# A change to a kernel

A Trainium2 kernel in raw Bass. Each change is traced through the code before it is run; then its result is given, and at the end why.

## The inputs

From the reference program:

~~~python
kernel_name = 'mk_xattn_seq_d2_seqx_r2_369d7a'
~~~

The reference program's inputs, by name, type and shape:

~~~text
x: float32 [32, 256, 512]
ctx_512: float32 [32, 256, 256]
fside_BxSxS_0: float32 [32, 256, 256]
L0_xattn_a_ln1_g: float32 [512]
L0_xattn_a_ln1_b: float32 [512]
L0_xattn_a_ln2_g: float32 [256]
L0_xattn_a_ln2_b: float32 [256]
L0_xattn_a_Wq: float32 [512, 512]
L0_xattn_a_bq: float32 [512]
L0_xattn_a_Wk: float32 [256, 512]
L0_xattn_a_bk: float32 [512]
L0_xattn_a_Wv: float32 [256, 512]
L0_xattn_a_bv: float32 [512]
L0_xattn_a_Wo: float32 [512, 512]
L0_xattn_a_bo: float32 [512]
L0_xattn_v_ln1_g: float32 [512]
L0_xattn_v_ln1_b: float32 [512]
L0_xattn_v_ln2_g: float32 [256]
L0_xattn_v_ln2_b: float32 [256]
L0_xattn_v_Wq: float32 [512, 512]
L0_xattn_v_bq: float32 [512]
L0_xattn_v_Wk: float32 [256, 512]
L0_xattn_v_bk: float32 [512]
L0_xattn_v_Wv: float32 [256, 512]
L0_xattn_v_bv: float32 [512]
L0_xattn_v_Wo: float32 [512, 512]
L0_xattn_v_bo: float32 [512]
L0_xattn_ln_g: float32 [512]
L0_xattn_ln_b: float32 [512]
L0_xattn_fc_W: float32 [512, 512]
L0_xattn_fc_b: float32 [512]
L1_xattn_Wq: float32 [512, 512]
L1_xattn_bq: float32 [512]
L1_xattn_Wk: float32 [256, 512]
L1_xattn_bk: float32 [512]
L1_xattn_Wv: float32 [256, 512]
L1_xattn_bv: float32 [512]
L1_xattn_Wo: float32 [512, 512]
L1_xattn_bo: float32 [512]
~~~

## The kernel

This version passes the check below. Parts that the changes do not touch are left out, as marked.

~~~python
from contextlib import ExitStack
import concourse.bass as bass
from concourse import mybir
F32 = mybir.dt.float32
F32R = mybir.dt.float32r
ALU = mybir.AluOpType
ACT = mybir.ActivationFunctionType
AX = mybir.AxisListType
P = 128
EPS = 1e-5
HI, LO = 0, 1
VECTORS = [(f"{k}_{name}", width) for k in ("a", "v")
           for name, width in (("g1", 512), ("g2", 256), ("bq", 512), ("bk", 512), ("bv", 512))]
VECTORS += [("1_bq", 512), ("1_bk", 512), ("1_bv", 512), ("ln_g", 512), ("ln_b", 512)]
ROWS = [("a_b1", 512), ("a_b2", 256), ("a_g1", 512), ("a_g2", 256), ("v_b1", 512), ("v_b2", 256), ("v_g1", 512),
        ("v_g2", 256), ("a_bo", 512), ("v_bo", 512), ("fc_b", 512), ("1_bo", 512)]
def build_kernel(nc, x, ctx, ctxT, fside, vectors, rows, weights, fc_W, out):
    B, L, D = x.shape
    K, C = ctx.shape[1:]
    E = weights["a"]["Wo"].shape[0]
    NT, NK, ND, NC, NE = L // P, K // P, D // P, C // P, E // P
    SCALE = float(E) ** -0.5
    ATT = ("a", "v", "1")
# ... lines 24 to 29 left out
    with ExitStack() as stack:
        def sb(name, shape, dt=F32, on=stack):
            return on.enter_context(nc.sbuf_tensor("t_" + name, shape, dt))
        def sem(name):
            return stack.enter_context(nc.semaphore(name))
        M = {k: sb(f"M_{k}", [P, 2, ND, C], F32R) for k in ATT}
# ... lines 36 to 40 left out
        bias_attn = sb("bias_attn", [P, D])
        bias_fc = sb("bias_fc", [P, D])
        bias_1 = sb("bias_1", [P, D])
        ident = sb("ident", [P, P])
        banks = [stack.enter_context(nc.psum_tensor(f"bank{j}", [P, 512], F32)) for j in range(8)]
        x_in, x_hat = (sb(n, [P, NT, D]) for n in ("x_in", "x_hat"))
        ctx_in, fside_in, ctx1_in, a_hat, v_hat = (
            sb(n, [P, NK, C]) for n in ("ctx_in", "fside_in", "ctx1_in", "a_hat", "v_hat"))
        ctxT1_in = sb("ctxT1_in", [P, NC, K])
        xT = sb("xT", [P, 2, ND, L], F32R)
        kT = {k: sb(f"kT_{k}", [P, 2, NC, K], F32R) for k in "av"}
        o_hat = sb("o_hat", [P, NT, D])
        shift, top, total, exp_bias, row_sum, inverse = (
            {k: sb(f"{n}_{k}", [P, NT]) for k in "av1"}
            for n in ("shift", "top", "total", "exp_bias", "row_sum", "inverse"))
        NS = 3 * 2
        stats, moments = sb("stats", [P, NS, 6]), sb("moments", [P, NS, 2])
        var, rstd, neg_mean, offset = (sb(n, [P, NS]) for n in ("var", "rstd", "neg_mean", "offset"))
        o_stats, o_moments = sb("o_stats", [P, NT, 6]), sb("o_moments", [P, NT, 2])
        o_var, o_rstd, o_neg_mean, o_offset = (sb(n, [P, NT]) for n in ("o_var", "o_rstd", "o_neg_mean", "o_offset"))
        power = sb("power", [P, NS])
        ones = sb("ones", [P, P])
        cols = sb("cols", [P, n_columns])
        kb, vb, qb = ({k: sb(f"{n}_{k}", [P, NE]) for k in ("a", "v")} for n in ("kb", "vb", "qb"))
        qk = {k: sb(f"qk_{k}", [P, 1]) for k in ATT}
        with ExitStack() as folding:
            row = {n: sb(f"row_{n}", [P, width], on=folding) for n, width in ROWS
                   if n[2:] in ("b1", "b2", "g2") or n == "v_bo"}
            raw = [dict(WqT=sb(f"WqT{j}", [P, NE, D], on=folding), WkT=sb(f"WkT{j}", [P, NE, C], on=folding),
                        WvT=sb(f"WvT{j}", [P, NE, C], on=folding), Wo=sb(f"Wo{j}", [P, NE, D], on=folding))
                   for j in range(2)]
            raw_fc = sb("raw_fc", [P, ND, D], on=folding)
            M_full = sb("M_full", [P, ND, C], on=folding)
            O_full = sb("O_full", [P, NC, D], on=folding)
            terms = sb("terms", [P, NE, 256], on=folding)
            u_part, row_part, row_term = (sb(n, [P, D], on=folding) for n in ("u_part", "row_part", "row_term"))
            m_part, m_term = (sb(n, [P, C], on=folding) for n in ("m_part", "m_term"))
        x_bias, o, y = (sb(n, [P, NT, D]) for n in ("x_bias", "o", "y"))
        oT, yT = (sb(n, [P, 2, ND, L], F32R) for n in ("oT", "yT"))
        kT["1"] = sb("kT_1", [P, 2, NC, K], F32R)
        rows_split, qT, pT, cT = ({k: sb(f"{n}_{k}", [P, 2, 2, 256], F32R) for k in "av1"}
                                  for n in ("rows", "qT", "pT", "cT"))
        probs = {k: sb(f"probs_{k}", [P, NT, K]) for k in "av1"}
        A0, A1, A2, F0, F1, F2, N0, N1 = banks
        names = """
            x_loaded ctx_loaded fside_loaded ctx1_loaded ctxT1_loaded out0_stored out1_stored
            q_a_done q_v_done q_1_done s_a_done s_v_done s_1_done pT_a_done pT_v_done pT_1_done
            c_a_done c_v_done c_1_done xT0_done xT1_done oT0_done oT1_done yT0_done yT1_done
# ... lines 89 to 100 left out
        """.split()
        names += [f"qk_weights_{k}" for k in ATT] + [f"vo_weights_{k}" for k in ATT]
        names += """
            columns_loaded rows_a_loaded rows_v_loaded biases_loaded fc_loaded ident_ready ones_ready
            G_done H_done u_done m_done row_done kb_ready qb_half qb_ready vb_ready qk_ready
            u_step row_added M_scaled M_high M_split O_scaled O_high O_split
            u_copied m_copied row_copied row_step m_step fc_high fc_split
        """.split()
        s = {n: sem(n) for n in names}
        def column(name, j=None):
            at, width = vector_at[name]
            return cols[:, at:at + width] if j is None else cols[:, at + j:at + j + 1]
        def kbias(k):
            return kb[k] if k in kb else column(k + "_bk")
        def qbias(k):
            return qb[k] if k in qb else column(k + "_bq")
        def vbias(k):
            return vb[k] if k in vb else column(k + "_bv")
        G_bank, H_bank, u_bank, small_bank, row_bank = banks[0:2], banks[2:4], banks[4], banks[5], banks[6]
        x_rows = x.rearrange("b (t p) d -> b p t d", p=P)
        ctx_rows = ctx.rearrange("b (t p) d -> b p t d", p=P)
        ctxT_rows = ctxT.rearrange("b (t p) d -> b p t d", p=P)
        fside_rows = fside.rearrange("b (t p) d -> b p t d", p=P)
        out_rows = out.rearrange("b (t p) d -> b p t d", p=P)
        STEPS = 2 * (NE - 1)
        block = stack.enter_context(nc.Block())
        HEAD = [(-1, "N"), (0, "NA"), (1, "NAF")]
        TAIL = [(B - 1, "AFZ"), (B, "FZ"), (B + 1, "Z")]
        def whole_program(engine, fold, iteration):
            fold(0, "a")
            fold(1, "v")
            iteration(*HEAD[0])
            fold(2, "1")
            fold(3, "fc")
            for i, stages in HEAD[1:]:
                iteration(i, stages)
            with engine.Fori(2, B - 1) as i:
                iteration(i, "NAFZ")
            for i, stages in TAIL:
                iteration(i, stages)
        @block.sync
        def _(sp):
            def load_weights(n, k, names, sem_name):
                for name in names:
                    sp.dma_start(raw[n % 2][name][:, :, :],
                                 weights[k][name].rearrange("(c p) n -> p c n", p=P)).then_inc(s[sem_name], 16)
            def spread_row(target, name, sem_name):
                sp.dma_start(target[:, :], rows[name].partition_broadcast(P)).then_inc(s[sem_name], 16)
            def fold(n, k):
                if n == 0:
                    sp.dma_start(cols[:, :], vectors).then_inc(s["columns_loaded"], 16)
                if n < 2:
                    load_weights(n, k, ("WqT", "WkT"), "qk_weights_" + k)
                    for name in ("b2", "b1", "g2"):
                        spread_row(row[f"{k}_{name}"], f"{k}_{name}", f"rows_{k}_loaded")
                    spread_row(u[k], k + "_g1", f"rows_{k}_loaded")
                    load_weights(n, k, ("WvT", "Wo"), "vo_weights_" + k)
                if n == 1:
                    for target, name in ((bias_attn, "a_bo"), (row["v_bo"], "v_bo"), (bias_1, "1_bo"), (bias_fc, "fc_b")):
                        spread_row(target, name, "biases_loaded")
                    sp.dma_start(raw_fc[:, :, :], fc_W.rearrange("(c p) n -> p c n", p=P)).then_inc(s["fc_loaded"], 16)
                if n == 2:
                    sp.wait_ge(s["G_done"], 1)
                    sp.wait_ge(s["u_step"], NE)
                    sp.wait_ge(s["m_step"], STEPS)
                    load_weights(n, k, ("WqT", "WkT"), "qk_weights_1")
                    sp.wait_ge(s["H_done"], 1)
                    sp.wait_ge(s["row_step"], STEPS)
                    load_weights(n, k, ("WvT", "Wo"), "vo_weights_1")
            def iteration(i, stages):
                n, a, f, z = i + 1, i, i - 1, i - 2
                if "F" in stages:
                    sp.wait_ge(s["rows_1_split"], f)
                    sp.dma_start(ctx1_in[:, :, :], ctx_rows[f]).then_inc(s["ctx1_loaded"], 16)
                    sp.wait_ge(s["kT_1_split"], f)
                    sp.dma_start(ctxT1_in[:, :, :], ctxT_rows[f]).then_inc(s["ctxT1_loaded"], 16)
                if "N" in stages:
                    sp.wait_ge(s["a_hat_ready"], n)
                    sp.dma_start(ctx_in[:, :, :], ctx_rows[n]).then_inc(s["ctx_loaded"], 16)
                    sp.wait_ge(s["v_hat_ready"], n)
                    sp.dma_start(fside_in[:, :, :], fside_rows[n]).then_inc(s["fside_loaded"], 16)
                    sp.wait_ge(s["x_bias_ready"], n)
                    sp.dma_start(x_in[:, :, :], x_rows[n]).then_inc(s["x_loaded"], 16)
                if "Z" in stages:
                    sp.wait_ge(s["z0_ready"], z + 1)
                    sp.dma_start(out_rows[z, :, 0], y[:, 0, :]).then_inc(s["out0_stored"], 16)
                    sp.wait_ge(s["z1_ready"], z + 1)
                    sp.dma_start(out_rows[z, :, 1], y[:, 1, :]).then_inc(s["out1_stored"], 16)
# ... lines 189 to 192 left out
        def _(pe):
            def product3(out, left, right, chunks):
                passes = [(h, g) for h, g in ((HI, HI), (HI, LO), (LO, HI))]
                for c in range(chunks):
                    for h, g in passes:
                        mm = pe.matmul(out, left(h, c), right(g, c), start=c == 0 and (h, g) == (HI, HI),
                                       stop=c == chunks - 1 and (h, g) == (LO, HI))
                return mm
            def project(bank, k, source):
                for j in range(NC):
                    mm = product3(bank[:, j * L:(j + 1) * L], lambda h, c: M[k][:, h, c, j * P:(j + 1) * P],
                                  lambda g, c: source[:, g, c, :], ND)
                return mm
            def scores(bank, k):
                for t in range(NT):
                    mm = product3(bank[:, t * K:(t + 1) * K], lambda h, c: qT[k][:, h, c, t * P:(t + 1) * P],
                                  lambda g, c: kT[k][:, g, c, :], NC)
                return mm
            def turn(bank, blocks):
                for j, b in enumerate(blocks):
                    mm = pe.transpose(bank[:, j * P:(j + 1) * P], b, ident[:, :])
                return mm
            def turned_probs(k):
                return [probs[k][:, t, c * P:(c + 1) * P] for c in range(NK) for t in range(NT)]
            def mix(bank, k):
                for j in range(NC):
                    mm = product3(bank[:, j * L:(j + 1) * L], lambda h, c: rows_split[k][:, h, c, j * P:(j + 1) * P],
                                  lambda g, c: pT[k][:, g, c, :], NK)
                return mm
            def turned(tile, half):
                return [tile[:, t, c * P:(c + 1) * P] for c in (2 * half, 2 * half + 1) for t in range(NT)]
            def attention_out(bank, t):
                for k in "av":
                    for c in range(NC):
                        for h, g in ((HI, HI), (HI, LO), (LO, HI)):
                            mm = pe.matmul(bank[:, :], cT[k][:, h, c, t * P:(t + 1) * P], Wvo[k][:, g, c, :],
                                           start=k == "a" and c == 0 and (h, g) == (HI, HI),
                                           stop=k == "v" and c == NC - 1 and (h, g) == (LO, HI))
                return mm
            def iteration(i, stages):
# ... lines 233 to 267 left out
                if "F" in stages:
                    pe.wait_ge(s["oT0_split"], f + 1)
                    pe.wait_ge(s["oT1_split"], f + 1)
                    product3(F2[:, :], lambda h, c: oT[:, h, c, 0:P],
                             lambda g, c: Wfc[:, g, c, :], ND).then_inc(s["fc0_done"], 1)
                    product3(F0[:, :], lambda h, c: oT[:, h, c, P:2 * P],
                             lambda g, c: Wfc[:, g, c, :], ND).then_inc(s["fc1_done"], 1)
                if "A" in stages:
                    pe.wait_ge(s["probs_a"], a + 1)
                    turn(A1, turned_probs("a")).then_inc(s["pT_a_done"], 1)
                    pe.wait_ge(s["probs_v"], a + 1)
                    turn(A2, turned_probs("v")).then_inc(s["pT_v_done"], 1)
                if "N" in stages:
                    pe.wait_ge(s["ident_ready"], 2)
                    pe.wait_ge(s["x_hat_ready"], n + 1)
                    if "Z" in stages:
                        pe.wait_ge(s["z0_ready"], z + 1)
                        pe.wait_ge(s["z1_ready"], z + 1)
                    turn(N0, turned(x_hat, 0)).then_inc(s["xT0_done"], 1)
                    turn(N1, turned(x_hat, 1)).then_inc(s["xT1_done"], 1)
                if "F" in stages:
                    pe.wait_ge(s["y1_ready"], f + 1)
# ... lines 290 to 298 left out
                if "F" in stages:
                    pe.wait_ge(s["yT0_split"], f + 1)
                    pe.wait_ge(s["yT1_split"], f + 1)
                    project(F0, "1", yT).then_inc(s["q_1_done"], 1)
                if "A" in stages:
                    pe.wait_ge(s["c_a_split"], a + 1)
                    pe.wait_ge(s["c_v_split"], a + 1)
                    attention_out(A2, 0).then_inc(s["attn0_done"], 1)
                if "F" in stages:
                    pe.wait_ge(s["q_1_split"], f + 1)
                    pe.wait_ge(s["kT_1_split"], f + 1)
                    scores(F1, "1").then_inc(s["s_1_done"], 1)
                if "A" in stages:
                    attention_out(A1, 1).then_inc(s["attn1_done"], 1)
                if "N" in stages:
                    pe.wait_ge(s["a_hat_ready"], n + 1)
                    pe.wait_ge(s["xT0_split"], n + 1)
                    turn(N0, [a_hat[:, t, c * P:(c + 1) * P] for c in range(NC) for t in range(NK)]).then_inc(s["kT_a_done"], 1)
                    pe.wait_ge(s["v_hat_ready"], n + 1)
                    pe.wait_ge(s["xT1_split"], n + 1)
                    turn(N1, [v_hat[:, t, c * P:(c + 1) * P] for c in range(NC) for t in range(NK)]).then_inc(s["kT_v_done"], 1)
                if "F" in stages:
                    pe.wait_ge(s["probs_1"], f + 1)
                    turn(F2, turned_probs("1")).then_inc(s["pT_1_done"], 1)
            def fold(n, k):
                def whole(out, left, right):
                    for e in range(NE):
                        mm = pe.matmul(out, left(e), right(e), start=e == 0, stop=e == NE - 1)
                    return mm
                if k == "fc":
                    pe.wait_ge(s["row_copied"], 2)
                    pe.wait_ge(s["row_step"], 4 * STEPS)
                    pe.matmul(row_bank[:, :], ones[:, :], row_part[:, :], start=True, stop=True).then_inc(s["row_done"], 1)
                    pe.wait_ge(s["fc_split"], 1)
                    pe.wait_ge(s["M_split"], 3)
                    pe.wait_ge(s["O_split"], 3)
                    pe.wait_ge(s["m_copied"], 3)
                    pe.wait_ge(s["u_copied"], 3)
                    pe.wait_ge(s["row_copied"], 3)
                    return
                w = raw[n % 2]
                pe.wait_ge(s["qk_weights_" + k], 32)
                pe.wait_ge(s["M_split"], n)
                for i in range(ND):
                    mm = whole(G_bank[i // 2][:, (i % 2) * C:(i % 2 + 1) * C],
                               lambda e: w["WqT"][:, e, i * P:(i + 1) * P], lambda e: w["WkT"][:, e, :])
                mm.then_inc(s["G_done"], 1)
                pe.wait_ge(s["vo_weights_" + k], 32)
                pe.wait_ge(s["O_scaled"], n)
                for j in range(NC):
                    mm = whole(H_bank[j][:, :], lambda e: w["WvT"][:, e, j * P:(j + 1) * P], lambda e: w["Wo"][:, e, :])
                mm.then_inc(s["H_done"], 1)
                pe.wait_ge(s["ones_ready"], 1)
                pe.wait_ge(s["u_step"], NE * (n + 1))
                pe.wait_ge(s["u_copied"], n)
                pe.matmul(u_bank[:, :], ones[:, :], u_part[:, :], start=True, stop=True).then_inc(s["u_done"], 1)
                pe.wait_ge(s["m_step"], (n + 1) * STEPS)
                pe.wait_ge(s["qk_ready"], n + 1)
                pe.wait_ge(s["m_copied"], n)
                pe.matmul(small_bank[:, NC:NC + 1], ones[:, :], qk[k][:, :], start=True, stop=True)
                for j in range(NC):
                    mm = pe.matmul(small_bank[:, j:j + 1], m_part[:, j * P:(j + 1) * P], ones[:, 0:1], start=True, stop=True)
                mm.then_inc(s["m_done"], 1)
                pe.wait_ge(s["row_step"], (n + 1) * STEPS)
                if k == "1":
                    pe.wait_ge(s["row_copied"], 1)
                pe.matmul(row_bank[:, :], ones[:, :], row_part[:, :], start=k != "v", stop=k != "a").then_inc(s["row_done"], 1)
            whole_program(pe, fold, iteration)
        def halves(tile, part, half):
            return tile[:, part, 2 * half:2 * half + 2, :].rearrange("p c l -> p (c l)")
        def flat(tile, part):
            return tile[:, part, :, :].rearrange("p c l -> p (c l)")
        @block.scalar
        def _(act):
            def high(target, bank, name, count):
                act.wait_ge(s[name + "_done"], count)
                act.copy(target, bank[:, :]).then_inc(s[name + "_high"], 1)
            def high_q(k, bank, count):
                act.wait_ge(s[f"q_{k}_done"], count)
                act.activation(qT[k][:, HI, 0, :], bank[:, 0:L], ACT.Identity, bias=m[k][:, 0:1])
                act.activation(qT[k][:, HI, 1, :], bank[:, L:2 * L], ACT.Identity,
                               bias=m[k][:, 1:2]).then_inc(s[f"q_{k}_high"], 1)
            def exponentials(k, bank, count):
                act.wait_ge(s["bias_" + k], count)
                for t in range(NT):
                    ins = act.activation(probs[k][:, t, :], bank[:, t * K:(t + 1) * K], ACT.Exp, scale=SCALE,
                                         bias=exp_bias[k][:, t:t + 1], accum_out=row_sum[k][:, t:t + 1])
                ins.then_inc(s["exp_" + k], 1)
            def iteration(i, stages):
                n, a, f, z = i + 1, i, i - 1, i - 2
                if "A" in stages:
                    high_q("a", A0, a + 1)
                if "F" in stages:
                    act.wait_ge(s["o_offset_ready"], f + 1)
                    for t in range(NT):
                        ins = act.activation(o_hat[:, t, :], o[:, t, :], ACT.Identity, bias=o_offset[:, t:t + 1],
                                             scale=o_rstd[:, t:t + 1])
                    ins.then_inc(s["o_hat_ready"], 1)
                if "Z" in stages:
                    high(flat(cT["1"], HI), F0, "c_1", z + 1)
                if "A" in stages:
                    act.wait_ge(s["a_hat_ready"], a + 1)
                    act.wait_ge(s["c_a_done"], a)
                    act.copy(flat(rows_split["a"], HI), a_hat[:, :, :].rearrange("p c l -> p (c l)")).then_inc(s["rows_a_high"], 1)
                    act.wait_ge(s["v_hat_ready"], a + 1)
                    act.wait_ge(s["c_v_done"], a)
                    act.copy(flat(rows_split["v"], HI), v_hat[:, :, :].rearrange("p c l -> p (c l)")).then_inc(s["rows_v_high"], 1)
                    high_q("v", A1, a + 1)
                if "F" in stages:
                    high(halves(oT, HI, 0), F1, "oT0", f + 1)
                    high(halves(oT, HI, 1), F2, "oT1", f + 1)
                    act.wait_ge(s["ctx1_loaded"], 16 * (f + 1))
                    act.wait_ge(s["c_1_done"], f)
                    act.copy(flat(rows_split["1"], HI), ctx1_in[:, :, :].rearrange("p c l -> p (c l)")).then_inc(s["rows_1_high"], 1)
                if "A" in stages:
                    exponentials("a", A2, a + 1)
                    exponentials("v", A0, a + 1)
                if "F" in stages:
                    act.wait_ge(s["ctxT1_loaded"], 16 * (f + 1))
                    act.wait_ge(s["s_1_done"], f)
                    act.copy(flat(kT["1"], HI), ctxT1_in[:, :, :].rearrange("p c l -> p (c l)")).then_inc(s["kT_1_high"], 1)
                if "A" in stages:
                    high(flat(pT["a"], HI), A1, "pT_a", a + 1)
                    high(flat(pT["v"], HI), A2, "pT_v", a + 1)
                if "N" in stages:
                    high(halves(xT, HI, 0), N0, "xT0", n + 1)
                    high(halves(xT, HI, 1), N1, "xT1", n + 1)
                if "F" in stages:
                    high(halves(yT, HI, 0), F1, "yT0", f + 1)
                    high(halves(yT, HI, 1), F2, "yT1", f + 1)
                if "A" in stages:
                    high(flat(cT["a"], HI), A0, "c_a", a + 1)
                    high(flat(cT["v"], HI), A1, "c_v", a + 1)
                if "F" in stages:
                    high_q("1", F0, f + 1)
                    exponentials("1", F1, f + 1)
                if "N" in stages:
                    high(flat(kT["a"], HI), N0, "kT_a", n + 1)
                    high(flat(kT["v"], HI), N1, "kT_v", n + 1)
                if "F" in stages:
                    high(flat(pT["1"], HI), F2, "pT_1", f + 1)
            def fold(n, k):
                if k == "fc":
                    act.wait_ge(s["fc_loaded"], 16)
                    for j in range(ND):
                        ins = act.activation(Wfc[:, HI, j, :], raw_fc[:, j, :], ACT.Identity, scale=column("ln_g", j))
                    ins.then_inc(s["fc_high"], 1)
                    return
                if k == "1":
                    act.wait_ge(s["G_done"], n + 1)
                    for j in range(2):
                        ins = act.copy(halves(M[k], HI, j), G_bank[j][:, :])
                    ins.then_inc(s["M_high"], 1)
                else:
                    act.wait_ge(s["M_scaled"], n + 1)
                    act.copy(flat(M[k], HI), M_full[:, :, :].rearrange("p c l -> p (c l)")).then_inc(s["M_high"], 1)
                act.wait_ge(s["H_done"], n + 1)
                act.wait_ge(s["O_split"], n)
                for j in range(NC):
                    if k == "1":
                        ins = act.copy(O_full[:, j, :], H_bank[j][:, :])
                    else:
                        ins = act.activation(O_full[:, j, :], H_bank[j][:, :], ACT.Identity, scale=column(k + "_g2", j))
                ins.then_inc(s["O_scaled"], 1)
                act.wait_ge(s["O_scaled"], n + 1)
                act.copy(flat(Wvo[k], HI), O_full[:, :, :].rearrange("p c l -> p (c l)")).then_inc(s["O_high"], 1)
            whole_program(act, fold, iteration)
        @block.vector
        def _(dve):
            def low(target, source, high, name, count):
                dve.wait_ge(s[name + "_high"], count)
                dve.tensor_tensor(target, source, high, ALU.subtract).then_inc(s[name + "_split"], 1)
            def low_q(k, bank, count):
                dve.wait_ge(s[f"q_{k}_high"], count)
                for j in range(NC):
                    ins = dve.scalar_tensor_tensor(out=qT[k][:, LO, j, :], in0=bank[:, j * L:(j + 1) * L],
                                                   scalar=m[k][:, j:j + 1], in1=qT[k][:, HI, j, :],
                                                   op0=ALU.add, op1=ALU.subtract)
                ins.then_inc(s[f"q_{k}_split"], 1)
            def softmax_bias(k, bank, count):
                dve.wait_ge(s[f"s_{k}_done"], count)
                dve.tensor_reduce(top[k][:, :], bank[:, :].rearrange("p (t l) -> p t l", t=NT), AX.X,
                                  ALU.max).then_inc(s["top_" + k], 1)
                dve.wait_ge(s["top_" + k], 2 * count - 1)
                dve.scalar_tensor_tensor(out=total[k][:, :], in0=top[k][:, :], scalar=SCALE, in1=shift[k][:, :],
                                         op0=ALU.mult, op1=ALU.add).then_inc(s["top_" + k], 1)
                dve.wait_ge(s["top_" + k], 2 * count)
                dve.tensor_tensor(exp_bias[k][:, :], shift[k][:, :], total[k][:, :],
                                  ALU.subtract).then_inc(s["bias_" + k], 1)
# ... lines 488 to 494 left out
            def add_shift(k, source):
                for t in range(NT):
                    ins = dve.tensor_tensor_reduce(o_hat[:, t, :], source[:, t, :], u[k][:, :], SCALE, u0[k][:, 0:1],
                                                   ALU.mult, ALU.add, shift[k][:, t:t + 1])
                return ins
            def iteration(i, stages):
# ... lines 501 to 522 left out
                if "Z" in stages:
                    dve.wait_ge(s["y_bias_ready"], z + 1)
                    dve.wait_ge(s["z0_done"], z + 1)
                    dve.tensor_tensor(y[:, 0, :], N0[:, :], y[:, 0, :], ALU.add).then_inc(s["z0_ready"], 1)
                if "N" in stages:
                    dve.wait_ge(s["stats_ready"], 1)
# ... lines 529 to 533 left out
                if "N" in stages:
                    dve.wait_ge(s["moments_ready"], n + 1)
                    dve.tensor_scalar(neg_mean[:, :], moments[:, :, 0], -1.0, None, ALU.mult)
                    dve.tensor_scalar(var[:, :], moments[:, :, 1], EPS, None, ALU.add).then_inc(s["var_ready"], 1)
                if "Z" in stages:
                    dve.wait_ge(s["z1_done"], z + 1)
                    dve.tensor_tensor(y[:, 1, :], N1[:, :], y[:, 1, :], ALU.add).then_inc(s["z1_ready"], 1)
                if "A" in stages:
                    softmax_bias("a", A2, a + 1)
# ... lines 543 to 545 left out
                if "F" in stages:
                    dve.wait_ge(s["o_bias_ready"], f + 1)
                    dve.wait_ge(s["fc0_done"], f + 1)
                    dve.wait_ge(s["out0_stored"], 16 * f)
                    dve.tensor_tensor(y[:, 0, :], F2[:, :], o[:, 0, :], ALU.add)
                if "N" in stages:
                    dve.wait_ge(s["x_hat_ready"], n + 1)
                    if "F" in stages:
                        dve.wait_ge(s["shift_1"], f)
                    add_shift("a", x_hat).then_inc(s["shift_a"], 1)
                if "F" in stages:
                    dve.wait_ge(s["fc1_done"], f + 1)
                    dve.wait_ge(s["out1_stored"], 16 * f)
                    dve.tensor_tensor(y[:, 1, :], F0[:, :], o[:, 1, :], ALU.add).then_inc(s["y1_ready"], 1)
                if "A" in stages:
                    low(flat(pT["a"], LO), A1[:, :], flat(pT["a"], HI), "pT_a", a + 1)
                    low(flat(pT["v"], LO), A2[:, :], flat(pT["v"], HI), "pT_v", a + 1)
                if "N" in stages:
                    low(halves(xT, LO, 0), N0[:, :], halves(xT, HI, 0), "xT0", n + 1)
                    low(halves(xT, LO, 1), N1[:, :], halves(xT, HI, 1), "xT1", n + 1)
                if "F" in stages:
                    low(halves(yT, LO, 0), F1[:, :], halves(yT, HI, 0), "yT0", f + 1)
                    low(halves(yT, LO, 1), F2[:, :], halves(yT, HI, 1), "yT1", f + 1)
                if "N" in stages:
                    dve.wait_ge(s["shift_a"], n + 1)
                    add_shift("v", x_hat).then_inc(s["shift_v"], 1)
                if "A" in stages:
# ... lines 573 to 580 left out
                if "A" in stages:
                    dve.wait_ge(s["x_bias_ready"], a + 1)
                    dve.wait_ge(s["attn0_done"], a + 1)
                    dve.tensor_tensor(o[:, 0, :], A2[:, :], x_bias[:, 0, :], ALU.add).then_inc(s["o0_ready"], 1)
                if "F" in stages:
                    dve.wait_ge(s["shift_1"], f + 1)
# ... lines 587 to 592 left out
                if "A" in stages:
                    dve.wait_ge(s["attn1_done"], a + 1)
                    dve.tensor_tensor(o[:, 1, :], A1[:, :], x_bias[:, 1, :], ALU.add).then_inc(s["o1_ready"], 1)
                    dve.wait_ge(s["o1_ready"], a + 1)
                    dve.bn_stats(o_stats[:, 1, :], o[:, 1, :]).then_inc(s["o_stats_ready"], 1)
                    dve.wait_ge(s["o_stats_ready"], 1)
                    dve.wait_ge(s["o_stats_ready"], a + 1)
                    for t in range(NT):
                        ins = dve.bn_aggr(o_moments[:, t, :], o_stats[:, t, :])
                    ins.then_inc(s["o_moments_ready"], 1)
                    dve.wait_ge(s["o_moments_ready"], a + 1)
                    dve.tensor_scalar(o_neg_mean[:, :], o_moments[:, :, 0], -1.0, None, ALU.mult)
                    dve.tensor_scalar(o_var[:, :], o_moments[:, :, 1], EPS, None, ALU.add).then_inc(s["o_var_ready"], 1)
                if "F" in stages:
                    low(flat(pT["1"], LO), F2[:, :], flat(pT["1"], HI), "pT_1", f + 1)
                if "N" in stages:
                    low(flat(kT["a"], LO), N0[:, :], flat(kT["a"], HI), "kT_a", n + 1)
                    low(flat(kT["v"], LO), N1[:, :], flat(kT["v"], HI), "kT_v", n + 1)
            def fold(n, k):
                if k == "fc":
                    dve.wait_ge(s["fc_high"], 1)
                    for j in range(ND):
                        ins = dve.scalar_tensor_tensor(out=Wfc[:, LO, j, :], in0=raw_fc[:, j, :], scalar=column("ln_g", j),
                                                       in1=Wfc[:, HI, j, :], op0=ALU.mult, op1=ALU.subtract)
                    ins.then_inc(s["fc_split"], 1)
                    dve.wait_ge(s["row_done"], 4)
                    dve.tensor_tensor(bias_fc[:, :], row_bank[:, :], bias_fc[:, :], ALU.add).then_inc(s["row_copied"], 1)
                    return
                normed = k in kb
                w = raw[n % 2]
                dve.wait_ge(s["columns_loaded"], 16)
                dve.wait_ge(s["qk_weights_" + k], 32)
                def sums(target, matrix, vector, first, chunks, done):
                    width = vector.shape[-1]
                    for j, e in enumerate(chunks):
                        term = terms[:, j * width // 256:(j + 1) * width // 256, :].rearrange("p a b -> p (a b)")
                        ins = dve.tensor_tensor_reduce(term, matrix[:, e, :], vector[:, :], 1.0, first[:, e:e + 1],
                                                       ALU.mult, ALU.add, target[:, e:e + 1])
                    ins.then_inc(s[done], 1)
                    dve.wait_ge(s[done], n + 1)
                if normed:
                    dve.wait_ge(s[f"rows_{k}_loaded"], 64)
                    sums(kb[k], w["WkT"], row[k + "_b2"], column(k + "_bk"), range(NE), "kb_ready")
                    sums(qb[k], w["WqT"], row[k + "_b1"], column(k + "_bq"), (0, 1), "qb_half")
                    sums(qb[k], w["WqT"], row[k + "_b1"], column(k + "_bq"), (2, 3), "qb_ready")
                    dve.wait_ge(s["vo_weights_" + k], 32)
                    sums(vb[k], w["WvT"], row[k + "_b2"], column(k + "_bv"), range(NE), "vb_ready")
                dve.tensor_tensor_reduce(terms[:, 0, 0:NE], qbias(k)[:, :], kbias(k)[:, :], 1.0, 0.0,
                                         ALU.mult, ALU.add, qk[k][:, :]).then_inc(s["qk_ready"], 1)
                dve.wait_ge(s["qk_ready"], n + 1)
                dve.wait_ge(s["u_done"], n)
                dve.tensor_scalar(u_part[:, :], w["WqT"][:, 0, :], kbias(k)[:, 0:1], None,
                                  ALU.mult).then_inc(s["u_step"], 1)
                for e in range(1, NE):
                    dve.wait_ge(s["u_step"], NE * n + e)
                    ins = dve.scalar_tensor_tensor(out=u_part[:, :], in0=w["WqT"][:, e, :], scalar=kbias(k)[:, e:e + 1],
                                                   in1=u_part[:, :], op0=ALU.mult, op1=ALU.add)
                    ins.then_inc(s["u_step"], 1)
                dve.wait_ge(s["G_done"], n + 1)
                if normed:
# ... lines 653 to 658 left out
                    dve.tensor_tensor(flat(M[k], LO), M_full[:, :, :].rearrange("p c l -> p (c l)"), flat(M[k], HI),
                                      ALU.subtract).then_inc(s["M_split"], 1)
                else:
                    dve.wait_ge(s["M_high"], n + 1)
                    for j in range(2):
                        ins = dve.tensor_tensor(halves(M[k], LO, j), G_bank[j][:, :], halves(M[k], HI, j), ALU.subtract)
                    ins.then_inc(s["M_split"], 1)
                dve.wait_ge(s["M_split"], n + 1)
                dve.wait_ge(s["u_done"], n + 1)
                if normed:
                    dve.tensor_tensor(u[k][:, :], u_bank[:, :], u[k][:, :], ALU.mult).then_inc(s["u_copied"], 1)
                else:
                    dve.tensor_copy(u[k][:, :], u_bank[:, :]).then_inc(s["u_copied"], 1)
                dve.wait_ge(s["m_done"], n + 1)
                if normed:
                    dve.tensor_tensor(m[k][:, :], small_bank[:, 0:NC], column(k + "_g2"), ALU.mult)
                else:
                    dve.tensor_copy(m[k][:, :], small_bank[:, 0:NC])
                dve.tensor_scalar(u0[k][:, :], small_bank[:, NC:NC + 1], SCALE, None, ALU.mult).then_inc(s["m_copied"], 1)
                dve.wait_ge(s["O_high"], n + 1)
                dve.tensor_tensor(flat(Wvo[k], LO), O_full[:, :, :].rearrange("p c l -> p (c l)"), flat(Wvo[k], HI),
                                  ALU.subtract).then_inc(s["O_split"], 1)
                if k != "a":
                    dve.wait_ge(s["biases_loaded"], 64)
                    bias = bias_attn if k == "v" else bias_1
                    if k == "v":
                        dve.tensor_tensor(bias[:, :], bias[:, :], row["v_bo"][:, :], ALU.add).then_inc(s["row_added"], 1)
                        dve.wait_ge(s["row_added"], 1)
                    dve.wait_ge(s["row_done"], n + 1)
                    dve.tensor_tensor(bias[:, :], row_bank[:, :], bias[:, :], ALU.add).then_inc(s["row_copied"], 1)
            whole_program(dve, fold, iteration)
        @block.gpsimd
        def _(pool):
            pool.memset(ones[:, :], 1.0).then_inc(s["ones_ready"], 1)
            pool.memset(ident[:, :], 0.0).then_inc(s["ident_ready"], 1)
            pool.wait_ge(s["ident_ready"], 1)
# ... lines 695 to 698 left out
            def normalise(target, source, scale, shift, t):
                return pool.tensor_scalar(target[:, t, :], source[:, t, :], scale, shift, ALU.mult, ALU.add)
            def low(target, source, high, name, count):
                pool.wait_ge(s[name + "_high"], count)
                pool.tensor_tensor(target, source, high, ALU.subtract).then_inc(s[name + "_split"], 1)
            def iteration(i, stages):
                n, a, f, z = i + 1, i, i - 1, i - 2
                if "F" in stages:
                    pool.wait_ge(s["o_var_ready"], f + 1)
                    pool.tensor_tensor(o_rstd[:, :], o_var[:, :], power[:, 0:NT], ALU.pow).then_inc(s["o_rstd_ready"], 1)
                    pool.wait_ge(s["o_rstd_ready"], f + 1)
                    pool.tensor_tensor(o_offset[:, :], o_neg_mean[:, :], o_rstd[:, :], ALU.mult).then_inc(s["o_offset_ready"], 1)
                if "A" in stages:
                    pool.wait_ge(s["x_loaded"], 16 * (a + 1))
                    pool.wait_ge(s["o1_ready"], a)
                    for t in range(NT):
                        ins = pool.tensor_tensor(x_bias[:, t, :], x_in[:, t, :], bias_attn[:, :], ALU.add)
                    ins.then_inc(s["x_bias_ready"], 1)
                    low(flat(rows_split["a"], LO), a_hat[:, :, :].rearrange("p c l -> p (c l)"), flat(rows_split["a"], HI), "rows_a", a + 1)
                    low(flat(rows_split["v"], LO), v_hat[:, :, :].rearrange("p c l -> p (c l)"), flat(rows_split["v"], HI), "rows_v", a + 1)
                if "F" in stages:
                    pool.wait_ge(s["o_hat_ready"], f + 1)
                    for t in range(NT):
                        ins = pool.tensor_tensor(o[:, t, :], o[:, t, :], bias_fc[:, :], ALU.add)
                    ins.then_inc(s["o_bias_ready"], 1)
                    low(flat(rows_split["1"], LO), ctx1_in[:, :, :].rearrange("p c l -> p (c l)"), flat(rows_split["1"], HI), "rows_1", f + 1)
                if "N" in stages:
                    pool.wait_ge(s["var_ready"], n + 1)
                    pool.tensor_tensor(rstd[:, :], var[:, :], power[:, :], ALU.pow).then_inc(s["rstd_ready"], 1)
                    pool.wait_ge(s["rstd_ready"], n + 1)
                    pool.tensor_tensor(offset[:, :], neg_mean[:, :], rstd[:, :], ALU.mult).then_inc(s["offset_ready"], 1)
                    pool.wait_ge(s["power_set"], 1)
                    pool.wait_ge(s["offset_ready"], n + 1)
                    pool.wait_ge(s["xT1_done"], n)
                    pool.wait_ge(s["shift_v"], n)
                    for t in range(NT):
                        ins = normalise(x_hat, x_in, rstd[:, t:t + 1], offset[:, t:t + 1], t)
                    ins.then_inc(s["x_hat_ready"], 1)
                    pool.wait_ge(s["power_set"], 1)
                    pool.wait_ge(s["rows_a_split"], n)
                    pool.wait_ge(s["kT_a_done"], n)
                    for t in range(NK):
                        ins = normalise(a_hat, ctx_in, rstd[:, NT + t:NT + t + 1], offset[:, NT + t:NT + t + 1], t)
                    ins.then_inc(s["a_hat_ready"], 1)
                    pool.wait_ge(s["power_set"], 1)
                    pool.wait_ge(s["rows_v_split"], n)
                    pool.wait_ge(s["kT_v_done"], n)
                    for t in range(NK):
                        ins = normalise(v_hat, fside_in, rstd[:, NT + NK + t:NT + NK + t + 1],
                                        offset[:, NT + NK + t:NT + NK + t + 1], t)
                    ins.then_inc(s["v_hat_ready"], 1)
                if "F" in stages:
                    low(flat(kT["1"], LO), ctxT1_in[:, :, :].rearrange("p c l -> p (c l)"), flat(kT["1"], HI), "kT_1", f + 1)
                    pool.wait_ge(s["yT1_done"], f + 1)
                    pool.wait_ge(s["shift_1"], f + 1)
                    for t in range(NT):
                        ins = pool.tensor_tensor(y[:, t, :], y[:, t, :], bias_1[:, :], ALU.add)
                    ins.then_inc(s["y_bias_ready"], 1)
            def weighted_sum(part, term, matrix, vector, before, step):
                def times(target, e):
                    column_e = vector[:, e:e + 1].to_broadcast([P, target.shape[-1]])
                    return pool.tensor_tensor(target[:, :], matrix[:, e, :], column_e, ALU.mult)
                times(part, 0)
                for e in range(1, NE):
                    times(term, e).then_inc(s[step], 1)
                    pool.wait_ge(s[step], before + 2 * e - 1)
                    ins = pool.tensor_tensor(part[:, :], part[:, :], term[:, :], ALU.add)
                    ins.then_inc(s[step], 1)
                    pool.wait_ge(s[step], before + 2 * e)
            def fold(n, k):
                w = raw[n % 2]
                if k == "fc":
                    pool.wait_ge(s["fc_loaded"], 16)
                    pool.wait_ge(s["row_done"], 3)
                    weighted_sum(row_part, row_term, raw_fc, column("ln_b"), STEPS * n, "row_step")
                    return
                pool.wait_ge(s["columns_loaded"], 16)
                pool.wait_ge(s["qk_weights_" + k], 32)
                if k in kb:
                    pool.wait_ge(s["qb_ready"], n + 1)
                pool.wait_ge(s["m_done"], n)
                weighted_sum(m_part, m_term, w["WkT"], qbias(k), STEPS * n, "m_step")
                pool.wait_ge(s["vo_weights_" + k], 32)
                if k in kb:
                    pool.wait_ge(s["vb_ready"], n + 1)
                pool.wait_ge(s["row_done"], n)
                weighted_sum(row_part, row_term, w["Wo"], vbias(k), STEPS * n, "row_step")
            whole_program(pool, fold, iteration)
def kernel(**inputs):
    import numpy as np
    import concourse.bacc as bacc
    from concourse.bass_utils import run_bass_kernel_spmd
    nc = bacc.Bacc("TRN2", target_bir_lowering=False, num_devices=1)
    arrays = {}
    def dram(name, a):
        arrays[name] = np.ascontiguousarray(a)
        return nc.dram_tensor(name, arrays[name].shape, mybir.dt.from_np(arrays[name].dtype), kind="ExternalInput").ap()
    prefix = {"a": "L0_xattn_a_", "v": "L0_xattn_v_", "1": "L1_xattn_"}
    source = {"ln1_g": "g1", "ln1_b": "b1", "ln2_g": "g2", "ln2_b": "b2"}
    named = {f"{k}_{source.get(name, name)}": np.asarray(inputs[prefix[k] + name])
             for k in "av1" for name in (*source, "bq", "bk", "bv", "bo") if prefix[k] + name in inputs}
    named |= {name: np.asarray(inputs["L0_xattn_" + name]) for name in ("ln_g", "ln_b", "fc_b")}
    vectors = dram("vectors", np.concatenate([named[n].reshape(-1, P).T for n, _ in VECTORS], axis=1))
    rows = {n: dram("row_" + n, named[n]) for n, _ in ROWS}
    weights = {}
    for k in "av1":
        Wq, Wk, Wv, Wo = (np.asarray(inputs[prefix[k] + n]) for n in ("Wq", "Wk", "Wv", "Wo"))
        own = {"WqT": Wq.T, "WkT": Wk.T, "WvT": Wv.T, "Wo": Wo}
        weights[k] = {n: dram(f"{n}_{k}", w) for n, w in own.items()}
    x = dram("x", inputs["x"])
    ctx = dram("ctx", inputs["ctx_512"])
    ctxT = dram("ctxT", np.asarray(inputs["ctx_512"]).transpose(0, 2, 1))
    fside = dram("fside", inputs["fside_BxSxS_0"])
    fc_W = dram("fc_W", inputs["L0_xattn_fc_W"])
    out = nc.dram_tensor("out", x.shape, F32, kind="ExternalOutput").ap()
    build_kernel(nc, x, ctx, ctxT, fside, vectors, rows, weights, fc_W, out)
    result = run_bass_kernel_spmd(nc, [arrays], core_ids=[0])
    return result.results[0]["out"]
~~~

## The check

Each version is built for the chip and then run in the instruction-level simulator with its race detector on. The run must end, and the outputs must be finite and agree with the reference within bounds. A version can fail by a data race, a semaphore race, a deadlock, NaN or inf, wrong values, a read of memory that it has not written, or a refusal by the build. The simulator fills memory that was never written with NaN and refuses most reads of bytes that still belong to an earlier tile. The race detector takes semaphore waits and drains, with what follows from them, as order. Queue order serves between TensorE's matmuls and transposes, except in the row-tile case below; on another engine it does not order a compute instruction's write after an earlier compute instruction's read, whatever the distance. It also counts as data races, when nothing orders them, two engines on one PSUM bank and 32-partition quadrant, reads included; two matmuls from different row tiles of one tiling mode into one bank and quadrant; and two Pool instructions in which different Q7 cores both read or both write the same 16 partitions, the cores being counted from each operand's start partition. A wait on an engine's compute instruction covers its earlier compute instructions. Most reads of SBUF or PSUM bytes last written under another tensor's name are refused, padding included.

## Change 1, to the kernel above

~~~diff
--- before.py
+++ after.py
@@ -64,19 +64,21 @@
         kb, vb, qb = ({k: sb(f"{n}_{k}", [P, NE]) for k in ("a", "v")} for n in ("kb", "vb", "qb"))
         qk = {k: sb(f"qk_{k}", [P, 1]) for k in ATT}
         with ExitStack() as folding:
+            raw_fc = sb("raw_fc", [P, ND, D], on=folding)
+            row_part, row_term = (sb(n, [P, D], on=folding) for n in ("row_part", "row_term"))
             row = {n: sb(f"row_{n}", [P, width], on=folding) for n, width in ROWS
                    if n[2:] in ("b1", "b2", "g2") or n == "v_bo"}
             raw = [dict(WqT=sb(f"WqT{j}", [P, NE, D], on=folding), WkT=sb(f"WkT{j}", [P, NE, C], on=folding),
                         WvT=sb(f"WvT{j}", [P, NE, C], on=folding), Wo=sb(f"Wo{j}", [P, NE, D], on=folding))
                    for j in range(2)]
-            raw_fc = sb("raw_fc", [P, ND, D], on=folding)
             M_full = sb("M_full", [P, ND, C], on=folding)
             O_full = sb("O_full", [P, NC, D], on=folding)
             terms = sb("terms", [P, NE, 256], on=folding)
-            u_part, row_part, row_term = (sb(n, [P, D], on=folding) for n in ("u_part", "row_part", "row_term"))
+            u_part = sb("u_part", [P, D], on=folding)
             m_part, m_term = (sb(n, [P, C], on=folding) for n in ("m_part", "m_term"))
-        x_bias, o, y = (sb(n, [P, NT, D]) for n in ("x_bias", "o", "y"))
-        oT, yT = (sb(n, [P, 2, ND, L], F32R) for n in ("oT", "yT"))
+        y = sb("y", [P, NT, D])
+        yT, oT = (sb(n, [P, 2, ND, L], F32R) for n in ("yT", "oT"))
+        x_bias, o = (sb(n, [P, NT, D]) for n in ("x_bias", "o"))
         kT["1"] = sb("kT_1", [P, 2, NC, K], F32R)
         rows_split, qT, pT, cT = ({k: sb(f"{n}_{k}", [P, 2, 2, 256], F32R) for k in "av1"}
                                   for n in ("rows", "qT", "pT", "cT"))
@@ -117,6 +119,7 @@
         def vbias(k):
             return vb[k] if k in vb else column(k + "_bv")
         G_bank, H_bank, u_bank, small_bank, row_bank = banks[0:2], banks[2:4], banks[4], banks[5], banks[6]
+        fc_row_bank = banks[3]
         x_rows = x.rearrange("b (t p) d -> b p t d", p=P)
         ctx_rows = ctx.rearrange("b (t p) d -> b p t d", p=P)
         ctxT_rows = ctxT.rearrange("b (t p) d -> b p t d", p=P)
@@ -124,18 +127,19 @@
         out_rows = out.rearrange("b (t p) d -> b p t d", p=P)
         STEPS = 2 * (NE - 1)
         block = stack.enter_context(nc.Block())
-        HEAD = [(-1, "N"), (0, "NA"), (1, "NAF")]
+        HEAD = [(-1, "N"), (-1, "T"), (0, "NTA"), (1, "NTAF")]
         TAIL = [(B - 1, "AFZ"), (B, "FZ"), (B + 1, "Z")]
         def whole_program(engine, fold, iteration):
             fold(0, "a")
             fold(1, "v")
             iteration(*HEAD[0])
             fold(2, "1")
+            iteration(*HEAD[1])
+            iteration(*HEAD[2])
             fold(3, "fc")
-            for i, stages in HEAD[1:]:
-                iteration(i, stages)
+            iteration(*HEAD[3])
             with engine.Fori(2, B - 1) as i:
-                iteration(i, "NAFZ")
+                iteration(i, "NTAFZ")
             for i, stages in TAIL:
                 iteration(i, stages)
         @block.sync
@@ -147,10 +151,11 @@
             def spread_row(target, name, sem_name):
                 sp.dma_start(target[:, :], rows[name].partition_broadcast(P)).then_inc(s[sem_name], 16)
             def fold(n, k):
+                if n < 2:
+                    load_weights(n, k, ("WkT", "WqT"), "qk_weights_" + k)
                 if n == 0:
                     sp.dma_start(cols[:, :], vectors).then_inc(s["columns_loaded"], 16)
                 if n < 2:
-                    load_weights(n, k, ("WqT", "WkT"), "qk_weights_" + k)
                     for name in ("b2", "b1", "g2"):
                         spread_row(row[f"{k}_{name}"], f"{k}_{name}", f"rows_{k}_loaded")
                     spread_row(u[k], k + "_g1", f"rows_{k}_loaded")
@@ -277,7 +282,7 @@
                     turn(A1, turned_probs("a")).then_inc(s["pT_a_done"], 1)
                     pe.wait_ge(s["probs_v"], a + 1)
                     turn(A2, turned_probs("v")).then_inc(s["pT_v_done"], 1)
-                if "N" in stages:
+                if "T" in stages:
                     pe.wait_ge(s["ident_ready"], 2)
                     pe.wait_ge(s["x_hat_ready"], n + 1)
                     if "Z" in stages:
@@ -310,7 +315,7 @@
                     scores(F1, "1").then_inc(s["s_1_done"], 1)
                 if "A" in stages:
                     attention_out(A1, 1).then_inc(s["attn1_done"], 1)
-                if "N" in stages:
+                if "T" in stages:
                     pe.wait_ge(s["a_hat_ready"], n + 1)
                     pe.wait_ge(s["xT0_split"], n + 1)
                     turn(N0, [a_hat[:, t, c * P:(c + 1) * P] for c in range(NC) for t in range(NK)]).then_inc(s["kT_a_done"], 1)
@@ -326,15 +331,9 @@
                         mm = pe.matmul(out, left(e), right(e), start=e == 0, stop=e == NE - 1)
                     return mm
                 if k == "fc":
-                    pe.wait_ge(s["row_copied"], 2)
                     pe.wait_ge(s["row_step"], 4 * STEPS)
-                    pe.matmul(row_bank[:, :], ones[:, :], row_part[:, :], start=True, stop=True).then_inc(s["row_done"], 1)
+                    pe.matmul(fc_row_bank[:, :], ones[:, :], row_part[:, :], start=True, stop=True).then_inc(s["row_done"], 1)
                     pe.wait_ge(s["fc_split"], 1)
-                    pe.wait_ge(s["M_split"], 3)
-                    pe.wait_ge(s["O_split"], 3)
-                    pe.wait_ge(s["m_copied"], 3)
-                    pe.wait_ge(s["u_copied"], 3)
-                    pe.wait_ge(s["row_copied"], 3)
                     return
                 w = raw[n % 2]
                 pe.wait_ge(s["qk_weights_" + k], 32)
@@ -363,6 +362,12 @@
                 if k == "1":
                     pe.wait_ge(s["row_copied"], 1)
                 pe.matmul(row_bank[:, :], ones[:, :], row_part[:, :], start=k != "v", stop=k != "a").then_inc(s["row_done"], 1)
+                if k == "1":
+                    pe.wait_ge(s["m_copied"], 3)
+                    pe.wait_ge(s["u_copied"], 3)
+                    pe.wait_ge(s["M_split"], 3)
+                    pe.wait_ge(s["O_split"], 3)
+                    pe.wait_ge(s["row_copied"], 2)
             whole_program(pe, fold, iteration)
         def halves(tile, part, half):
             return tile[:, part, 2 * half:2 * half + 2, :].rearrange("p c l -> p (c l)")
@@ -420,7 +425,7 @@
                 if "A" in stages:
                     high(flat(pT["a"], HI), A1, "pT_a", a + 1)
                     high(flat(pT["v"], HI), A2, "pT_v", a + 1)
-                if "N" in stages:
+                if "T" in stages:
                     high(halves(xT, HI, 0), N0, "xT0", n + 1)
                     high(halves(xT, HI, 1), N1, "xT1", n + 1)
                 if "F" in stages:
@@ -432,7 +437,7 @@
                 if "F" in stages:
                     high_q("1", F0, f + 1)
                     exponentials("1", F1, f + 1)
-                if "N" in stages:
+                if "T" in stages:
                     high(flat(kT["a"], HI), N0, "kT_a", n + 1)
                     high(flat(kT["v"], HI), N1, "kT_v", n + 1)
                 if "F" in stages:
@@ -560,7 +565,7 @@
                 if "A" in stages:
                     low(flat(pT["a"], LO), A1[:, :], flat(pT["a"], HI), "pT_a", a + 1)
                     low(flat(pT["v"], LO), A2[:, :], flat(pT["v"], HI), "pT_v", a + 1)
-                if "N" in stages:
+                if "T" in stages:
                     low(halves(xT, LO, 0), N0[:, :], halves(xT, HI, 0), "xT0", n + 1)
                     low(halves(xT, LO, 1), N1[:, :], halves(xT, HI, 1), "xT1", n + 1)
                 if "F" in stages:
@@ -605,7 +610,7 @@
                     dve.tensor_scalar(o_var[:, :], o_moments[:, :, 1], EPS, None, ALU.add).then_inc(s["o_var_ready"], 1)
                 if "F" in stages:
                     low(flat(pT["1"], LO), F2[:, :], flat(pT["1"], HI), "pT_1", f + 1)
-                if "N" in stages:
+                if "T" in stages:
                     low(flat(kT["a"], LO), N0[:, :], flat(kT["a"], HI), "kT_a", n + 1)
                     low(flat(kT["v"], LO), N1[:, :], flat(kT["v"], HI), "kT_v", n + 1)
             def fold(n, k):
@@ -616,7 +621,7 @@
                                                        in1=Wfc[:, HI, j, :], op0=ALU.mult, op1=ALU.subtract)
                     ins.then_inc(s["fc_split"], 1)
                     dve.wait_ge(s["row_done"], 4)
-                    dve.tensor_tensor(bias_fc[:, :], row_bank[:, :], bias_fc[:, :], ALU.add).then_inc(s["row_copied"], 1)
+                    dve.tensor_tensor(bias_fc[:, :], fc_row_bank[:, :], bias_fc[:, :], ALU.add).then_inc(s["row_copied"], 1)
                     return
                 normed = k in kb
                 w = raw[n % 2]
@@ -783,6 +788,10 @@
                     pool.wait_ge(s["vb_ready"], n + 1)
                 pool.wait_ge(s["row_done"], n)
                 weighted_sum(row_part, row_term, w["Wo"], vbias(k), STEPS * n, "row_step")
+                if k == "1":
+                    pool.wait_ge(s["row_done"], 3)
+                    pool.wait_ge(s["M_split"], 3)
+                    pool.wait_ge(s["O_split"], 3)
             whole_program(pool, fold, iteration)
 def kernel(**inputs):
     import numpy as np
~~~

### Trace

1. The hunks, in order.
- Layout: raw_fc, row_part and row_term now open the folding region. y, yT, oT, x_bias and o are reordered on top of it.
- fc_row_bank = banks[3], which is also H_bank[1] and F0.
- HEAD and whole_program: a new stage "T", and fold(3, "fc") now runs after iteration(0, "NTA").
- SP fold: WkT and WqT load before cols.
- PE, ACT and DVE: the transpose, high and low parts of "N" move under "T".
- PE fc fold: the waits row_copied 2, M_split 3, O_split 3, m_copied 3, u_copied 3 and row_copied 3 are gone. Its matmul goes to bank 3.
- PE fold "1": trailing waits m_copied 3, u_copied 3, M_split 3, O_split 3, row_copied 2.
- DVE fc fold: reads bank 3 into bias_fc.
- Pool fold "1": trailing waits row_done 3, M_split 3, O_split 3.

2. Layout in KiB per partition, with D=512, L=K=C=256. Folding: raw_fc 0-8, row_part 8-10, row_term 10-12, row 12-22 (v_bo at 20-22), WqT0 22-30, WkT0 30-34, WvT0 34-38, Wo0 38-46, raw[1] 46-70, M_full 70-74, O_full 74-78, terms 78-82, u_part 82-84, m_part and m_term 84-86. Later tensors: y 0-4, yT 4-12, oT 12-20, x_bias 20-24, o 24-28, kT_1 28-32, rows 32-44, qT 44-56, pT 56-68, cT 68-80, probs 80-86. The totals match, so space does not grow. Only y and yT lie on what the fc fold uses, and both are first written in "F", at i=1.

3. Does Pool overwrite live weights at i=0? x_bias covers v_bo and the head of WqT0. The last readers are DVE in fold 1 (v_bo), and PE (G) and DVE (u_step) in fold 2. Pool now waits row_done 3 (PE) and O_split 3 (DVE), which cover them. Pool's own reads of WkT0 and Wo0, under rows_split, are closed by the last `pool.wait_ge(s[step], before + 2 * e)`.

4. Does ACT overwrite them? `high_q("a", A0, a + 1)` waits q_a_done 1. PE issues that projection after fold "1", whose waits cover row_step 18 (Pool), M_split 3, O_split 3 and m_copied 3. Those ACT writes are ordered, and the DVE writes to qT, pT and cT follow ACT's.

5. Banks 0 to 2 at i=0: G and H readers finish with M_split 3 and O_split 3. N0 is bank 6; row_bank's second reader is row_copied 2, waited on by PE before "T". The counts agree: fold v gives 1, fold 1 gives 2, fc gives 3.

6. Bank 3: the fc matmul overwrites H_bank[1], whose ACT reads precede O_split 3. Iteration 0 has no "F". At i=1, the printed F0 write (`fc1_done`) follows `pe.wait_ge(s["oT0_split"], f + 1)`. The Pool and ACT iterations are printed whole and do not raise that semaphore, so the raise lies in left-out DVE lines, after DVE's fold fc. On that reading DVE's read of bank 3 is done before F0 is written.

7. Deadlock? T(-1) on PE needs x_hat_ready 1 from Pool's iteration -1, then xT0_split from DVE through ACT; all three reach it after fold "1". Pool at i=0 waits xT1_done 1 and kT_a_done 1, both from T(-1). The fc fold stands after i=0 on every engine: Pool gives row_step 24, PE then row_done 4, DVE then row_copied 3. No cycle shows.

8. y over raw_fc at i=1: DVE writes y after fc0_done, which follows PE's fc_split wait (ACT's and DVE's reads), and after o_bias_ready 1, which follows Pool's raw_fc reads. ACT's yT writes follow PE's yT0_done, hence row_part's matmul. Ordered.

9. The removed `pe.wait_ge(s["row_copied"], 3)` also ordered the writer of bias_fc against later engines. The write is DVE's `dve.tensor_tensor(bias_fc[:, :], fc_row_bank[:, :], bias_fc[:, :], ALU.add)`, after fc_split and after row_done 4. The reader is Pool at i=1: `pool.tensor_tensor(o[:, t, :], o[:, t, :], bias_fc[:, :], ALU.add)`. Which wait orders the two?

10. Pool's waits on other engines up to that read, at i=1 (f=0, a=1):
- o_var_ready 1: DVE in iteration 0, before DVE's fc fold.
- x_loaded 32: SP, after x_bias_ready 1.
- o1_ready 1: DVE in iteration 0.
- rows_a_high 2, rows_v_high 2 and o_hat_ready 1: ACT in iteration 1.

Pool's own fc fold waits fc_loaded, row_done 3 and row_step only. None reaches row_copied 3 directly.

11. What ACT brings: before those raises it waits q_a_done 2, o_offset_ready 1 (Pool), a_hat_ready 2, v_hat_ready 2, c_a_done 1 and c_v_done 1. The last two are PE at i=0; the hats are Pool at i=0. Only q_a_done 2 comes from PE after the fc fold, and there PE last waits `pe.wait_ge(s["fc_split"], 1)`. fc_split is raised by the last Wfc LO instruction, before the bias_fc add. A wait on a compute instruction covers the engine's earlier compute instructions, not this later one, and row_done 4 runs from PE to DVE, the wrong way.

12. Could the PE lines left out before project(A0, "a") add an order? They are not shown. The operands there are xT split 2 and bank A0 free, both from DVE at i=0. DVE work of iteration 1 on qT needs q_a_done 2 itself. No printed line waits row_copied 3 any more, on any engine. The Trainium skill's overview says the engines run in parallel and synchronize only through semaphores, so DVE standing before its add while Pool reads bias_fc is allowed.

13. bias_1 for comparison: Pool reads it after shift_1 1, raised by DVE in iteration 1, which covers row_copied 2. bias_attn is covered by M_split 3. Only bias_fc is left open.

14. Weighing: the layout, the bank move and the stage split close. The open pair is DVE's write of bias_fc in the fc fold against Pool's first read of it at i=1, after the wait on row_copied 3 was dropped and fc_split became the last gate. Nothing printed orders it, whatever the likely timing. The left-out PE and DVE lines leave some doubt. The forecast is a data race on bias_fc.

Verdict before the run: it fails with a data race (chance of passing: 20 in 100).

### Result

The version failed with a data race.

~~~text
RaceCondition: Single-core race (core 0)
READ(t_bias_fc) without proper synchronization with prior op WRITE(t_bias_fc) which is DVE instruction #178, but this READ is only synchronized with DVE instructions through #177.
Prior Instruction I-2003 : DVE TensorTensor wait:S[row_done]>=4 out=[dt.float32@t_bias_fc_set:[[512, 128], [1, 512]]] in=[dt.float32@bank3_set:[[512, 128], [1, 512]], dt.float32@t_bias_fc_set:[[512, 128], [1, 512]]] op=AluOpType.add  update:S[row_copied]++1
Current Instruction I-2613 :  PL TensorTensor wait:S[o_hat_ready]>=1 out=[dt.float32@t_o_set:[[1024, 128], [1, 512]]] in=[dt.float32@t_o_set:[[1024, 128], [1, 512]], dt.float32@t_bias_fc_set:[[512, 128], [1, 512]]] op=AluOpType.add 
~~~

## Trying a fix

Steps 9 to 12 found this fault. DVE instruction #178 is the `bias_fc` add that raises `row_copied` to 3; `fc_split` takes Pool's read I-2613 only through #177. Pool must wait for 3; its fc fold orders every later read once, without holding PE.

~~~diff
--- before.py
+++ after.py
@@ -777,4 +777,5 @@
                     pool.wait_ge(s["row_done"], 3)
                     weighted_sum(row_part, row_term, raw_fc, column("ln_b"), STEPS * n, "row_step")
+                    pool.wait_ge(s["row_copied"], 3)
                     return
                 pool.wait_ge(s["columns_loaded"], 16)
~~~

The wait directly covers DVE's third `row_copied` raise, so all Pool reads of `bias_fc` follow it. Its only new risk of deadlock is mild: Pool has already given `row_step` 24, and PE and DVE reach their fc folds using only Pool's iteration 0. All three raises are DVE's, so the count is sound. What remains is a second race hidden behind this one, in the overlaid layout or in left-out lines at iteration 1. Chance of passing: 86 in 100.

The patched version passed the check.

The run confirms the cure for the check; the patched version was not run on a chip. The wait gives up the overlap of DVE's add with Pool's earlier work at i=1; directly before Pool's `bias_fc` add it would hold less. "using only Pool's iteration 0" is false: `x_hat_ready` 1 comes from Pool's iteration -1, and its folds serve too. Reading #177 as the `fc_split` instruction is likely, not printed.

## Why change 1 failed

The check's text decides: a wait on an engine's compute instruction covers its earlier compute instructions, not the next. Before the change PE's later work stood behind the add, and `o_var_ready` 1 ordered it too, since DVE's iteration 0 followed its fc fold. The Trainium skill's overview calls unsynchronised access to the same memory a real hazard. On a chip the add would likely finish in time, but nothing guarantees it (not run).

The trace in hindsight. Steps 9 to 11 decided it, by following each Pool wait back. Step 10 also notes that `o_var_ready` 1 and `o1_ready` 1 now come before DVE's fc fold.

Recounted: the 86 KiB on both sides, `row_step` 18 and 24, `x_loaded` 32, `row_copied` 1, 2 and 3.

Step 6 inferred from left-out DVE lines that bank 3 is read before F0 is written, and step 12 left open whether PE's unseen lines add an order. The message settles step 12. The patched version, with one Pool wait added, passed, so the check found no fault in step 6's bank reuse, the overlay of steps 2 to 4 and 8, or the fold order of step 7. That wait orders Pool behind DVE's read of bank 3, and it also stands before Pool's `o_offset_ready` 1, for which ACT waits before its `o_hat` and `oT` writes. The pass therefore does not test step 6 without it, and step 6 still rests on the left-out lines. No second fault was named.

To carry over. When a change drops waits from one engine's setup, or moves a setup write behind an iteration, take each semaphore concerned, find the buffer whose write raises it, and trace every later read and write of that buffer to an order that remains. A semaphore raised one instruction earlier on the writer's queue does not cover that write.
